# A change to a kernel

A Trainium2 kernel in Tile. Each change is traced through the code before it is run; then its result is given, and at the end why.

## The inputs

From the reference program:

~~~python
kernel_name = 'mk_conv_preact_d2_conv_nchw512_ad2af8'
~~~

The reference program's inputs, by name, type and shape:

~~~text
x: float32 [8, 512, 32, 32]
L0_conv_cv1_w: float32 [512, 512, 1, 1]
L0_conv_cv1_bn: float32 [4, 512]
L0_conv_cv2_w: float32 [512, 1024, 1, 1]
L0_conv_cv2_bn: float32 [4, 512]
L0_conv_m_cv1_w: float32 [2, 256, 256, 3, 3]
L0_conv_m_cv1_bn: float32 [2, 4, 256]
L0_conv_m_qkv_w: float32 [2, 768, 256, 1, 1]
L0_conv_m_rw: float32 [2, 1, 4, 64, 1, 32]
L0_conv_m_rh: float32 [2, 1, 4, 64, 32, 1]
L0_conv_m_cv2_w: float32 [2, 256, 256, 1, 1]
L0_conv_m_cv2_bn: float32 [2, 4, 256]
L1_conv_dw_w: float32 [512, 1, 3, 3]
L1_conv_dw_b: float32 [512]
L1_conv_bn1_g: float32 [512]
L1_conv_bn1_b: float32 [512]
L1_conv_bn1_m: float32 [512]
L1_conv_bn1_v: float32 [512]
L1_conv_pw_w: float32 [512, 512, 1, 1]
L1_conv_pw_b: float32 [512]
L1_conv_bn2_g: float32 [512]
L1_conv_bn2_b: float32 [512]
L1_conv_bn2_m: float32 [512]
L1_conv_bn2_v: float32 [512]
~~~

## The kernel

This version passes the check below. Parts that the changes do not touch are left out, as marked.

~~~python
from contextlib import ExitStack
import concourse.bass as bass
import concourse.tile as tile
from concourse import mybir
from concourse._compat import with_exitstack
from concourse.masks import make_identity
F32 = mybir.dt.float32
AF = mybir.ActivationFunctionType
ALU = mybir.AluOpType
AX = mybir.AxisListType
P = 128
B, C, F = 8, 512, 32
HW = F * F
KC = C // P
C2 = 256
HEADS, HD = 4, 64
GROUP = 16
NBN = 24
BN0, BN1, BN2, BN3, BN4, BN5 = 0, 4, 8, 12, 16, 20
V_BN, V_AB, V_DW, V_RW, V_RH = 0, 96, 104, 140, 268
V_N = 396
LIMIT = 1e20
PITCH = F // 4 + 1
NWORK = 10
NRING = 4
@with_exitstack
def fast_kernel(
# ... lines 28 to 40 left out
):
    nc = tc.nc
    const = ctx.enter_context(tc.tile_pool(name="const", bufs=1))
    workp = ctx.enter_context(tc.tile_pool(name="work", bufs=NWORK))
    ringp = ctx.enter_context(tc.tile_pool(name="ring", bufs=NRING))
    dram = ctx.enter_context(tc.tile_pool(name="dram", bufs=1, space=bass.MemoryType.DRAM))
    small = ctx.enter_context(tc.tile_pool(name="small", bufs=4))
    ps_big = ctx.enter_context(tc.tile_pool(name="ps_big", bufs=2, space=bass.MemoryType.PSUM))
    ps_acc = ctx.enter_context(tc.tile_pool(name="ps_acc", bufs=3, space=bass.MemoryType.PSUM))
    ps_mm = ctx.enter_context(tc.tile_pool(name="ps_mm", bufs=1, space=bass.MemoryType.PSUM))
    def const_tile(shape, name):
        return const.tile(shape, F32, tag=name, name=name)
    def work_tile(name):
        return workp.tile([P, HW], F32, tag="work", name=name)
    def big_tile(name):
        return ps_big.tile([P, 2, 512], F32, tag="big", name=name)
    def bank_tile(name):
        return ps_acc.tile([P, 512], F32, tag="acc", name=name)
    pt = [const_tile([P, HW], f"pt{c}") for c in range(KC)]
    xt = [const_tile([P, HW], f"xt{c}") for c in range(KC)]
    h_all = const_tile([P, KC, HW], "ht")
    ht = [h_all[:, c, :] for c in range(KC)]
    def load_chunk(dst, b, c):
        nc.sync.dma_start(dst[c], x[b, c * P : (c + 1) * P, :])
    def load(dst, b):
        for c in range(KC):
            load_chunk(dst, b, c)
    load(pt, 0)
    v_sb = const_tile([P, V_N], "v_sb")
# ... lines 70 to 73 left out
    nc.scalar.dma_start(w1_sb, w1)
    wm2_sb = const_tile([P, 2, 2, C2], "wm2_sb")
    wpw_sb = const_tile([P, KC, C], "wpw_sb")
    y0 = const_tile([P, 2, HW], "y0")
    yp = [const_tile([P, 4, 2, F, PITCH], f"yp{l}") for l in range(2)]
    z = const_tile([P, 2, HW], "z")
    qy = const_tile([P, 2, HW], "qy")
    kr = const_tile([P, 2, HW], "kr")
    vt = const_tile([P, HW // P, C2], "vt")
    u_dram = [
        [dram.tile([P, 2, 3, 2, P], F32, tag=f"u{l}_{i}", name=f"u{l}") for i in range(6)]
        for l in range(2)
    ]
    raw = [[t.rearrange("p a b -> p (a b)")[:, : 6 * C2] for t in (qy, kr, vt)]]
    spare = h_all.rearrange("p a b -> p (a b)")
    raw.append([spare[:, i * 6 * C2 : (i + 1) * 6 * C2] for i in (0, 1, 0)])
    def load_raw(l, dy):
        nc.sync.dma_start(raw[l][dy], wm1[:, l, 3 * dy : 3 * dy + 3])
    for dy in range(3):
        load_raw(0, dy)
    ones = const_tile([P, HD], "ones")
    nc.gpsimd.memset(ones, 1.0)
# ... lines 96 to 101 left out
    bn = v_sb[:, V_BN : V_BN + 4 * NBN].rearrange("p (f n) -> p f n", n=NBN)
    sc = const_tile([P, NBN], "sc")
    bi = const_tile([P, NBN], "bi")
    nc.vector.tensor_scalar(sc[:, :BN4], bn[:, 3, :BN4], 1e-3, None, ALU.add)
    nc.vector.tensor_scalar(sc[:, BN4:], bn[:, 3, BN4:], 1e-5, None, ALU.add)
    nc.gpsimd.tensor_tensor(sc, sc, mhalf, ALU.pow)
    nc.vector.tensor_tensor(sc, sc, bn[:, 0, :], ALU.mult)
    nc.vector.tensor_tensor(bi, bn[:, 2, :], sc, ALU.mult)
    nc.vector.tensor_tensor(bi, bn[:, 1, :], bi, ALU.subtract)
    ab = const_tile([P, 8], "ab")
    nc.vector.tensor_tensor(ab, v_sb[:, V_AB : V_AB + 8], sc[:, BN4:], ALU.mult)
    nc.vector.tensor_tensor(bi[:, BN4:], bi[:, BN4:], ab, ALU.add)
    sc6 = const_tile([P, 4], "sc6")
    nc.vector.tensor_scalar(sc6, sc[:, BN2 : BN2 + 4], -1.0 / 6.0, None, ALU.mult)
    dw = v_sb[:, V_DW : V_DW + 9 * KC].rearrange("p (c t) -> p c t", t=9)
    rw = v_sb[:, V_RW : V_RW + 4 * F].rearrange("p (l m w) -> p l m w", l=2, w=F)
    rh = v_sb[:, V_RH : V_RH + 4 * F].rearrange("p (l m h) -> p l m h", l=2, h=F)
    def act(o, i, func, n):
        nc.scalar.activation(o, i, func, bias=bi[:, n : n + 1], scale=sc[:, n : n + 1])
    def img(ap):
        return ap.rearrange("p (h w) -> p h w", w=F)
    def flat(ps):
        return ps.rearrange("p n f -> p (n f)")
    def by_phase(ap):
        return ap.rearrange("p (h t r) -> p r h t", t=F // 4, r=4)
    def phases(ap):
        return ap.rearrange("p (r h t) -> p r h t", h=F, t=F // 4)
    def rows(ap):
        return ap.rearrange("p (q t) -> p q t", t=F // 4)
    def inner(t, m):
        return t[:, :, m, :, : F // 4]
    def kc2(ap):
        return ap.rearrange("p (m c) -> p m c", m=2)
    def pump(bg, n=1):
        for _ in range(min(n, len(bg))):
            bg.pop(0)()
    PAIRS = ((1, 2), (3, 4), (0, 5))
    def transform_weights(l, dy):
        g = [kc2(raw[l][dy][:, 2 * C2 * t : 2 * C2 * (t + 1)]) for t in range(3)]
        tt, stt = nc.vector.tensor_tensor, nc.vector.scalar_tensor_tensor
        def halves(t):
            return kc2(t[:, : 2 * C2]), kc2(t[:, 2 * C2 :])
        def store(j, t):
            for m in range(2):
                src = t.rearrange("p (i m k o) -> p i m k o", i=2, m=2, k=2)[:, :, m]
                for i in range(2):
                    nc.sync.dma_start(u_dram[l][3 * m + j][:, i, dy], src[:, i])
        def pair0():
            t, (a, _) = work_tile("ustage"), halves(work_tile("wtmp"))
            p, q = halves(t)
            tt(a, g[0], g[2], ALU.add)
            tt(p, a, g[1], ALU.add)
            tt(q, a, g[1], ALU.subtract)
            store(0, t)
        def pair1():
            t, (b, _) = work_tile("ustage"), halves(work_tile("wtmp"))
            p, q = halves(t)
            stt(b, g[2], 4.0, g[0], ALU.mult, ALU.add)
            stt(p, g[1], 2.0, b, ALU.mult, ALU.add)
            stt(q, g[1], -2.0, b, ALU.mult, ALU.add)
            store(1, t)
        def pair2():
            t = work_tile("ustage")
            p, q = halves(t)
            nc.vector.tensor_scalar(p, g[0], 1.5, None, ALU.mult)
            nc.vector.tensor_scalar(q, g[2], 6.0, None, ALU.mult)
            store(2, t)
        return [pair0, pair1, pair2]
    def ring_sources():
        for b in range(B):
            for l in range(2):
                for i in range(6):
                    yield u_dram[l][i].rearrange("p a b c d -> p (a b c d)"), 1536
                yield wqkv[:, l].rearrange("p k o -> p (k o)"), 1536
            for m in range(KC):
                yield w2[:, :, m * P : (m + 1) * P], 1024
    sources = list(ring_sources())
    ring = []
    held = [len(sources) - 7, 0]
    def ring_load(n=1):
        for _ in range(n):
            if len(sources) <= held[0]:
                held[1] += bool(held[0])
                continue
            src = sources.pop(0)
            t = ringp.tile([P, 1536], F32, tag="ring", name="wring")
            o = t[:, : src[1]]
            if src[1] == 1024:
                o = o.rearrange("p (k o) -> p k o", o=P)
            nc.sync.dma_start(o, src[0])
            ring.append(t)
    class Weights:
        def __enter__(self):
            return ring.pop(0)
        def __exit__(self, *_):
            ring_load()
    def group_norm(src, dst, chunks):
        n = len(chunks)
        mv = small.tile([P, n, 2], F32, tag=f"mv{n}", name="mv", bufs=2)
        gm, rs, nb = (
            small.tile([P, n], F32, tag=f"{t}{n}", name=t, bufs=2) for t in ("gm", "rs", "nb")
        )
        def stats(i, c):
            st = small.tile([P, 2, 6], F32, tag="st", name="st")
            for h in range(2):
                nc.vector.bn_stats(st[:, h, :], src[c][:, h * 512 : (h + 1) * 512])
            nc.vector.bn_aggr(mv[:, i, :], st)
        def groups():
            pm = ps_mm.tile([P, 512], F32, tag="mm", name="pm")
            nc.tensor.matmul(pm[:, :n], g_sb, mv[:, :, 0], start=True, stop=True)
            nc.vector.tensor_copy(gm, pm[:, :n])
            d = small.tile([P, n], F32, tag=f"d{n}", name="d", bufs=2)
            nc.vector.tensor_tensor(d, mv[:, :, 0], gm, ALU.subtract)
            nc.vector.tensor_tensor(d, d, d, ALU.mult)
            nc.vector.tensor_tensor(d, d, mv[:, :, 1], ALU.add)
            pv = ps_mm.tile([P, 512], F32, tag="mm", name="pv")
            nc.tensor.matmul(pv[:, :n], g_sb, d, start=True, stop=True)
            nc.vector.tensor_scalar(rs, pv[:, :n], 1e-5, None, ALU.add)
            nc.gpsimd.tensor_tensor(rs, rs, mhalf[:, :n], ALU.pow)
            nc.vector.scalar_tensor_tensor(nb, gm, -1.0, rs, ALU.mult, ALU.mult)
        def apply(i, c):
            nc.scalar.activation(
                dst(c), src[c], AF.Identity, bias=nb[:, i : i + 1], scale=rs[:, i : i + 1]
            )
        work = [lambda i=i, c=c: stats(i, c) for i, c in enumerate(chunks)]
        work.append(groups)
        work += [lambda i=i, c=c: apply(i, c) for i, c in enumerate(chunks)]
        return work
    def layer1_front():
        norm = {}
        def normed(c):
            norm[c] = work_tile("xn")
            return norm[c]
        gn = [group_norm(xt, normed, chunks) for chunks in ((0, 1), (2, 3))]
        work = [gn[0][0], gn[0][1], gn[0][2]]
        for c in range(KC):
            def tap(t, c=c):
                dst, src = img(ht[c]), img(norm[c])
                dy, dx = t // 3 - 1, t % 3 - 1
                o = dst[:, max(0, -dy) : F - max(0, dy), max(0, -dx) : F - max(0, dx)]
                i = src[:, max(0, dy) : F - max(0, -dy), max(0, dx) : F - max(0, -dx)]
                nc.vector.scalar_tensor_tensor(o, i, dw[:, c, t : t + 1], o, ALU.mult, ALU.add)
            def first(c=c):
                nc.vector.tensor_scalar(ht[c], norm[c], dw[:, c, 4:5], None, ALU.mult)
            def last(c=c):
                norm.pop(c)
                act(ht[c], ht[c], AF.Relu, BN4 + c)
                keep = small.tile([P, 1], F32, tag="keep", name="keep")
                nc.vector.tensor_reduce(keep, ht[c], AX.X, ALU.max)
                nc.vector.tensor_scalar(keep, keep, 4.0, None, ALU.is_ge)
                nc.gpsimd.tensor_scalar(ht[c], ht[c], keep, 1.0, ALU.mult, ALU.mult)
# ... lines 253 to 256 left out
            if c == 0:
                work.append(gn[1][0])
            if c == 1:
                work += [gn[1][1], gn[1][2]]
        return work
    def layer1_back(b):
        box = {}
        def half(m, n):
            ps = bank_tile("ps_pw")
            for k in range(KC):
                nc.tensor.matmul(
                    ps,
                    wpw_sb[:, k, m * P : (m + 1) * P],
                    ht[k][:, n * 512 : (n + 1) * 512],
                    start=(k == 0),
                    stop=(k == KC - 1),
                )
            if n == 0:
                box[m] = work_tile("pw")
            w = box[m]
            act(w[:, n * 512 : (n + 1) * 512], ps, AF.Relu, BN5 + m)
            if n == 0:
                return
            keep = small.tile([P, 1], F32, tag="keep2", name="keep2")
            nc.vector.tensor_reduce(keep, w, AX.X, ALU.max)
            nc.vector.tensor_scalar(keep, keep, 1e-3, None, ALU.is_ge)
            nc.vector.scalar_tensor_tensor(xt[m], w, keep, xt[m], ALU.mult, ALU.add)
            nc.sync.dma_start(out[b, m * P : (m + 1) * P, :], xt[m])
        return [lambda m=m, n=n: half(m, n) for m in range(KC) for n in range(2)]
    def cv1(bg, per):
        for m in (2, 3):
            ps = big_tile("ps_cv1")
            for k in range(KC):
                for n in range(2):
                    nc.tensor.matmul(
                        ps[:, n, :],
                        w1_sb[:, k, m * P : (m + 1) * P],
                        pt[k][:, n * 512 : (n + 1) * 512],
                        start=(k == 0),
                        stop=(k == KC - 1),
                    )
            act(inner(yp[0], m - 2), by_phase(flat(ps)), AF.Silu, BN0 + m)
            pump(bg, per)
        def half(m, n):
            ps = bank_tile("ps_y0")
            for k in range(KC):
                nc.tensor.matmul(
                    ps,
                    w1_sb[:, k, m * P : (m + 1) * P],
                    pt[k][:, n * 512 : (n + 1) * 512],
                    start=(k == 0),
                    stop=(k == KC - 1),
                )
            dst = phases(y0[:, m, :])[:, :, n * 16 : n * 16 + 16]
            act(dst, by_phase(ps), AF.Silu, BN0 + m)
        return [lambda m=m, n=n: half(m, n) for m in range(2) for n in range(2)]
    def conv3(l, bg, per):
        yf = yp[l].rearrange("p r k h t -> p (r k h t)")
        def tap(r, off):
            n = 2 * F * PITCH
            a = yf[:, r * n + off : (r + 1) * n + off]
            return a.rearrange("p (q t) -> p q t", t=PITCH)[:, :, : F // 4]
        d = [tap(3, -1), tap(0, 0), tap(1, 0), tap(2, 0), tap(3, 0), tap(0, 1)]
        pairs = [work_tile("v") for _ in PAIRS]
        def plane(p):
            i = [p in pair for pair in PAIRS].index(True)
            h = PAIRS[i].index(p)
            return pairs[i][:, h * 512 : (h + 1) * 512]
        def temps():
            t = work_tile("vtmp")
            return rows(t[:, :512]), rows(t[:, 512:])
        tt, stt = nc.vector.tensor_tensor, nc.vector.scalar_tensor_tensor
        a, b = temps()
        stt(a, d[2], -4.0, d[4], ALU.mult, ALU.add)
        stt(b, d[1], -4.0, d[3], ALU.mult, ALU.add)
        tt(rows(plane(1)), a, b, ALU.add)
        tt(rows(plane(2)), a, b, ALU.subtract)
        c, e = temps()
        tt(c, d[4], d[2], ALU.subtract)
        tt(e, d[3], d[1], ALU.subtract)
        stt(rows(plane(3)), e, 2.0, c, ALU.mult, ALU.add)
        stt(rows(plane(4)), e, -2.0, c, ALU.mult, ALU.add)
        g, h = temps()
        tt(g, d[0], d[2], ALU.subtract)
        tt(h, d[5], d[3], ALU.subtract)
        stt(rows(plane(0)), g, 4.0, c, ALU.mult, ALU.add)
        stt(rows(plane(5)), e, -4.0, h, ALU.mult, ALU.add)
        n8 = F // 4
        for m in range(2):
            ps = big_tile("ps_c3")
            pc = bank_tile("ps_c3e")
            banks = {1: (ps[:, 0, :], 0), 2: (ps[:, 1, :], 0), 3: (ps[:, 0, :], 1)}
            banks |= {4: (ps[:, 1, :], 1), 0: (pc, 0), 5: (pc, 1)}
            for pair in PAIRS:
                with Weights() as wt:
                    u = wt.rearrange("p (i y k o) -> p i y k o", i=2, y=3, k=2)
                    for pi, p in enumerate(pair):
                        bank, half = banks[p]
                        o = bank[:, half * 256 : (half + 1) * 256]
                        v = plane(p)
                        taps = [(1, 0), (1, 1), (0, 0), (0, 1), (2, 0), (2, 1)]
                        for i, (dy, k) in enumerate(taps):
                            to, of = max(0, 1 - dy) * n8, max(0, dy - 1) * n8
                            n = 256 - to - of
                            nc.tensor.matmul(
                                o[:, to : to + n],
                                u[:, pi, dy, k, :],
                                v[:, k * 256 + of : k * 256 + of + n],
                                start=(i == 0),
                                stop=(i == 5),
                            )
                        pump(bg, per)
            cb = work_tile("cb")[:, :512]
            nc.scalar.copy(cb, ps[:, 1, :])
            sd, y = work_tile("sd"), work_tile("y")
            tt(sd[:, :512], ps[:, 0, :], cb, ALU.add)
            tt(sd[:, 512:], ps[:, 0, :], cb, ALU.subtract)
            su, uu, dd, vv = (sd[:, i * 256 : (i + 1) * 256] for i in range(4))
            y4 = y.rearrange("p (r n) -> p r n", r=4)
            stt(y4[:, 0], uu, -0.25, su, ALU.mult, ALU.add)
            stt(y4[:, 3], vv, -2.0, dd, ALU.mult, ALU.add)
            ends = y4[:, 0:4:3]
            tt(ends, ends, pc.rearrange("p (r n) -> p r n", r=2), ALU.subtract)
            stt(y4[:, 1], vv, -0.5, dd, ALU.mult, ALU.add)
            tt(y4[:, 2], su, uu, ALU.subtract)
            n = 2 * l + m
            nc.scalar.activation(
                z[:, m, :],
                y,
                AF.Silu,
                bias=bi[:, BN2 + n : BN2 + n + 1],
                scale=sc6[:, n : n + 1],
            )
    def qkv(l, bg, per):
        with Weights() as wt:
            w = wt.rearrange("p (k o) -> p k o", k=2)
            def products(ms):
                tiles = [big_tile("ps_qk") for _ in ms]
                for k in range(2):
                    for m, ps in zip(ms, tiles):
                        for n in range(2):
                            nc.tensor.matmul(
                                ps[:, n, :],
                                w[:, k, m * P : (m + 1) * P],
                                z[:, k, n * 512 : (n + 1) * 512],
                                start=(k == 0),
                                stop=(k == 1),
                            )
                return tiles
            for m, ps in enumerate(products((2, 3))):
                kk = phases(kr[:, m, :])
                full = [P, 4, F, F // 4]
                col = rw[:, l, m, :].rearrange("p (t r) -> p r t", r=4)
                row = rh[:, l, m, :].unsqueeze(1).unsqueeze(3)
                nc.vector.tensor_tensor(
                    kk, phases(flat(ps)), col.unsqueeze(2).to_broadcast(full), ALU.add
                )
                nc.gpsimd.tensor_tensor(kk, kk, row.to_broadcast(full), ALU.add)
                pump(bg, per)
            for g in range(2):
                ps = ps_big.tile([P, 4, C2], F32, tag="big", name="ps_v")
                for j in range(4):
                    jt = 4 * g + j
                    for k in range(2):
                        nc.tensor.matmul(
                            ps[:, j, :],
                            z[:, k, jt * P : (jt + 1) * P],
                            w[:, k, 2 * C2 : 3 * C2],
                            start=(k == 0),
                            stop=(k == 1),
                        )
                nc.scalar.copy(vt[:, 4 * g : 4 * g + 4, :], ps)
                pump(bg, per)
            for m in range(2):
                (ps,) = products((m,))
                nc.scalar.copy(qy[:, m, :], flat(ps))
                pump(bg, per)
    def attention(fill):
        last = HW // P - 1
        steps = [(m, ih, jt) for m in range(2) for ih in range(2) for jt in range(HW // P)]
        es, sm, accs, rs = {}, {}, {}, {}
        quarters = [(r, c) for c in range(2) for r in range(2)]
        def half(r):
            return slice(r * HD, (r + 1) * HD)
        def scores(s):
            m, ih, jt = steps[s]
            ps = big_tile("ps_s")
            for a, c in quarters:
                j = jt * P + c * HD
                nc.tensor.matmul(
                    ps[half(c), a, :],
                    kr[half(a), m, j : j + HD],
# ... lines 449 to 481 left out
        def sums(s):
            m, ih, _ = steps[s]
            dn = ps_mm.tile([P, 512], F32, tag="mm", name="ps_dn")
            t = sm.pop((m, ih))
            for a in range(2):
                nc.tensor.matmul(dn[half(a), :], ones, t[:, a, :], start=True, stop=True)
            n = rng_used[0]
            rng_used[0] += 2
            r = rs[s] = work_tile("r")
            nc.scalar.activation(r[:, 512:], dn, AF.Copy, accum_out=rng[:, n : n + 1])
            nc.vector.reciprocal(r[:, :512], r[:, 512:])
            return n
        def scale(s, n):
            m, ih, _ = steps[s]
            r = rs.pop(s)
            zz = z[:, m, ih * 512 : (ih + 1) * 512]
            nc.vector.tensor_tensor(zz, zz, r[:, :512], ALU.mult)
            nc.scalar.activation(
                r[:, 512:], r[:, :512], AF.Copy, accum_out=rng[:, n + 1 : n + 2]
            )
        done = []
        for s in range(len(steps) + 2):
            if s < len(steps):
                scores(s)
            if s >= 2:
                values(s - 2)
            if s >= 4 and s - 4 < len(steps) and steps[s - 4][2] == last:
                done.append((s - 4, sums(s - 4)))
            if done and s - done[0][0] >= 8:
                scale(*done.pop(0))
        for d in done:
            scale(*d)
        pump(fill)
        s = len(steps) - 1
        n = sums(s)
        scale(s, n)
        pump(fill)
    def cv2m(l):
        for n in range(2):
            for m in range(2):
                ps = bank_tile("ps_m2")
                for k in range(2):
                    nc.tensor.matmul(
                        ps,
                        wm2_sb[:, l, k, m * P : (m + 1) * P],
                        z[:, k, n * 512 : (n + 1) * 512],
                        start=(k == 0),
                        stop=(k == 1),
                    )
                t = work_tile("m2")[:, :512]
                act(t, ps, AF.Silu, BN3 + 2 * l + m)
                r = slice(2 * n, 2 * n + 2)
                dst = inner(yp[1], m) if l == 0 else phases(qy[:, m, :])
                nc.vector.tensor_tensor(dst[:, r], phases(t), inner(yp[l], m)[:, r], ALU.add)
    def cv2(bg, per):
        def rhs(k, n):
            i, m = k // 2, k % 2
            if i in (1, 2):
                return yp[i - 1][:, 2 * n : 2 * n + 2, m, :, : F // 4]
            return (y0 if i == 0 else qy)[:, m, n * 512 : (n + 1) * 512]
        for m in range(KC):
            ps = big_tile("ps_cv2")
            with Weights() as wt:
                w = wt[:, : 2 * KC * P].rearrange("p (k o) -> p k o", o=P)
                for k in range(2 * KC):
                    for n in range(2):
                        nc.tensor.matmul(
                            ps[:, n, :],
                            w[:, k, :],
# ... lines 551 to 553 left out
                        )
            t = work_tile("c2")
            act(by_phase(t), phases(flat(ps)), AF.Silu, BN1 + m)
            nc.vector.tensor_tensor(xt[m], t, xt[m], ALU.add)
            pump(bg, per[m])
    gn = group_norm(pt, lambda c: pt[c], range(KC))
    pump(gn, len(gn))
    for dy in range(3):
        work = transform_weights(0, dy)
        pump(work, 3)
    ring_load(NRING)
    nc.sync.dma_start(wm2_sb, wm2)
    nc.sync.dma_start(wpw_sb, wpw)
    back = []
    front = [lambda: load_raw(1, 0), lambda: load_raw(1, 1)] + transform_weights(1, 0)
    front += [lambda: load_raw(1, 2)] + transform_weights(1, 1) + transform_weights(1, 2)
    for b in range(B):
        y0_work = cv1(front, 6 if b else 0)
        pump(y0_work, 2)
        conv3(0, front, 1)
        pump(front, len(front))
        if b == 0:
            held[0] = 0
            ring_load(held[1])
        qkv(0, [], 0)
        attention(y0_work)
        cv2m(0)
        pump(back, 2)
        if b + 1 < B:
            load(pt, b + 1)
            front = group_norm(pt, lambda c: pt[c], range(KC))
        conv3(1, [], 0)
        qkv(1, front, 2)
        pump(front, len(front))
        pump(back, 4)
        for c in range(KC - 1):
            load_chunk(xt, b, c)
        attention(back)
        load_chunk(xt, b, KC - 1)
        cv2m(1)
        front = layer1_front()
        cv2(front, (1, 12, 11, 4))
        back = layer1_back(b)
    pump(front, len(front))
    pump(back, len(back))
    nc.vector.tensor_scalar(rng, rng, LIMIT, None, ALU.is_lt)
    oks = small.tile([P, 1], F32, tag="oks", name="oks", bufs=1)
    nc.vector.tensor_reduce(oks, rng, AX.X, ALU.min)
    pk = ps_mm.tile([P, 512], F32, tag="mm", name="pk")
    nc.tensor.matmul(pk[:1, :1], oks, ones[:, :1], start=True, stop=True)
    nc.vector.tensor_scalar(flag, pk[:1, :1], P - 0.5, None, ALU.is_lt)
@with_exitstack
def general_kernel(
# ... lines 607 to 618 left out
):
    nc = tc.nc
    const = ctx.enter_context(tc.tile_pool(name="g_const", bufs=1))
    epool = ctx.enter_context(tc.tile_pool(name="g_epool", bufs=2))
    accp = ctx.enter_context(tc.tile_pool(name="g_accp", bufs=1))
    small = ctx.enter_context(tc.tile_pool(name="g_small", bufs=4))
    ps_big = ctx.enter_context(tc.tile_pool(name="gps_big", bufs=2, space=bass.MemoryType.PSUM))
    ps_t = ctx.enter_context(tc.tile_pool(name="gps_t", bufs=2, space=bass.MemoryType.PSUM))
    ps_mm = ctx.enter_context(tc.tile_pool(name="gps_mm", bufs=2, space=bass.MemoryType.PSUM))
    def const_tile(shape, name):
        return const.tile(shape, F32, tag=name, name=name)
    pt = [const_tile([P, HW], f"pt{c}") for c in range(KC)]
    xt = [const_tile([P, HW], f"xt{c}") for c in range(KC)]
    def load(dst, b):
        for c in range(KC):
            nc.sync.dma_start(dst[c], x[bass.ds(b, 1), c * P : (c + 1) * P, :].rearrange("o c n -> (o c) n"))
    v_sb = const_tile([P, V_N], "v_sb")
    nc.scalar.dma_start(v_sb, vecs)
# ... lines 637 to 640 left out
    wm1_sb = const_tile([P, 2, 9, 2, 2, P], "wm1_sb")
    wqkv_sb = const_tile([P, 2, 2, 3 * C2], "wqkv_sb")
    wm2_sb = const_tile([P, 2, 2, C2], "wm2_sb")
    w2_sb = const_tile([P, 2 * KC, C], "w2_sb")
# ... lines 645 to 660 left out
    qy = const_tile([P, 2, HW], "qy")
    kr = const_tile([P, 2, HW], "kr")
    vt = const_tile([P, HW // P, C2], "vt")
    at = [const_tile([P, 4, 512], f"at{i}") for i in range(2)]
    bn = v_sb[:, V_BN : V_BN + 4 * NBN].rearrange("p (f n) -> p f n", n=NBN)
    sc = const_tile([P, NBN], "sc")
# ... lines 667 to 673 left out
    ab = const_tile([P, 8], "ab")
# ... lines 675 to 679 left out
    def act(o, i, func, n):
        nc.scalar.activation(o, i, func, bias=bi[:, n : n + 1], scale=sc[:, n : n + 1])
    def img(ap):
        return ap.rearrange("p (h w) -> p h w", w=F)
    def flat(ps):
        return ps.rearrange("p n f -> p (n f)")
    def inner(t, m):
        return t[:, m, 1 : F + 1, 1 : F + 1]
    def group_norm(src, dst):
        mv = small.tile([P, KC, 2], F32, tag="mv", name="mv", bufs=2)
        gm = small.tile([P, KC], F32, tag="gm", name="gm", bufs=2)
        rs = small.tile([P, KC], F32, tag="rs", name="rs", bufs=2)
        def stats(c):
            st = small.tile([P, 2, 6], F32, tag="st", name="st")
            for n in range(2):
                nc.vector.bn_stats(st[:, n, :], src[c][:, n * 512 : (n + 1) * 512])
            nc.vector.bn_aggr(mv[:, c, :], st)
        def groups():
            pm = ps_mm.tile([P, 512], F32, tag="mm", name="pm")
            nc.tensor.matmul(pm[:, :KC], g_sb, mv[:, :, 0], start=True, stop=True)
            nc.vector.tensor_copy(gm, pm[:, :KC])
            d = small.tile([P, KC], F32, tag="d", name="d", bufs=2)
            nc.vector.tensor_tensor(d, mv[:, :, 0], gm, ALU.subtract)
            nc.vector.tensor_tensor(d, d, d, ALU.mult)
            nc.vector.tensor_tensor(d, d, mv[:, :, 1], ALU.add)
            pv = ps_mm.tile([P, 512], F32, tag="mm", name="pv")
            nc.tensor.matmul(pv[:, :KC], g_sb, d, start=True, stop=True)
            nc.vector.tensor_scalar(rs, pv[:, :KC], 1e-5, None, ALU.add)
            nc.gpsimd.tensor_tensor(rs, rs, mhalf[:, :KC], ALU.pow)
        def apply(c):
            nc.vector.tensor_scalar(
                dst[c], src[c], gm[:, c : c + 1], rs[:, c : c + 1], ALU.subtract, ALU.mult
            )
        work = [lambda c=c: stats(c) for c in range(KC)]
        work.append(groups)
        work += [lambda c=c: apply(c) for c in range(KC)]
        return work
    def layer1_front():
        work = group_norm(xt, pt)
        for c in range(KC):
            src = img(pt[c])
            acc = accp.tile([P, HW], F32, tag="acc", name="acc")
            dst = img(acc)
            def tap(t, c=c, src=src, dst=dst):
                dy, dx = t // 3 - 1, t % 3 - 1
                o = dst[:, max(0, -dy) : F - max(0, dy), max(0, -dx) : F - max(0, dx)]
                i = src[:, max(0, dy) : F - max(0, -dy), max(0, dx) : F - max(0, -dx)]
                nc.vector.scalar_tensor_tensor(o, i, dw[:, c, t : t + 1], o, ALU.mult, ALU.add)
            def first(c=c, acc=acc):
                nc.vector.tensor_scalar(acc, pt[c], dw[:, c, 4:5], None, ALU.mult)
            def last(c=c, acc=acc):
                act(pt[c], acc, AF.Relu, BN4 + c)
                keep = small.tile([P, 1], F32, tag="keep", name="keep")
                nc.vector.tensor_reduce(keep, pt[c], AX.X, ALU.max)
                nc.vector.tensor_scalar(keep, keep, 4.0, None, ALU.is_ge)
                nc.gpsimd.tensor_scalar(pt[c], pt[c], keep, 1.0, ALU.mult, ALU.mult)
# ... lines 736 to 739 left out
    def layer1_back(b):
        for m in range(KC):
            ps = ps_big.tile([P, 2, 512], F32, tag="big", name="gps_pw")
# ... lines 743 to 752 left out
            keep = small.tile([P, 1], F32, tag="keep2", name="keep2")
# ... lines 754 to 757 left out
    def cv1():
        for m in (2, 3, 0, 1):
            ps = ps_big.tile([P, 2, 512], F32, tag="big", name="gps_cv1")
            for k in range(KC):
                for n in range(2):
                    nc.tensor.matmul(
                        ps[:, n, :],
                        w1_sb[:, k, m * P : (m + 1) * P],
                        pt[k][:, n * 512 : (n + 1) * 512],
                        start=(k == 0),
                        stop=(k == KC - 1),
                    )
            if m < 2:
                act(y0[:, m, :], flat(ps), AF.Silu, BN0 + m)
            else:
                act(inner(yp[0], m - 2), img(flat(ps)), AF.Silu, BN0 + m)
    def conv3(l):
        src = yp[l]
        for m in range(2):
            ps = ps_big.tile([P, 2, 512], F32, tag="big", name="gps_c3")
            for i in range(18):
                t, k = i // 2, i % 2
                dy, dx = t // 3, t % 3
                for n in range(2):
                    nc.tensor.matmul(
                        ps[:, n, :],
                        wm1_sb[:, l, t, m, k, :],
                        src[:, k, dy + 16 * n : dy + 16 * n + 16, dx : dx + F],
                        start=(i == 0),
                        stop=(i == 17),
                    )
            act(z[:, m, :], flat(ps), AF.Silu, BN2 + 2 * l + m)
    def qkv(l):
        for m in range(4):
            ps = ps_big.tile([P, 2, 512], F32, tag="big", name="gps_qk")
            for k in range(2):
                for n in range(2):
                    nc.tensor.matmul(
                        ps[:, n, :],
                        wqkv_sb[:, l, k, m * P : (m + 1) * P],
                        z[:, k, n * 512 : (n + 1) * 512],
                        start=(k == 0),
                        stop=(k == 1),
                    )
            if m < 2:
                nc.scalar.activation(qy[:, m, :], flat(ps), AF.Copy, scale=HD ** -0.5)
            else:
                kk = img(kr[:, m - 2, :])
                nc.vector.tensor_tensor(
                    kk,
                    img(flat(ps)),
                    rw[:, l, m - 2, :].unsqueeze(1).to_broadcast([P, F, F]),
                    ALU.add,
                )
                nc.gpsimd.tensor_tensor(
                    kk, kk, rh[:, l, m - 2, :].unsqueeze(2).to_broadcast([P, F, F]), ALU.add
                )
        for g in range(2):
            ps = ps_big.tile([P, 4, C2], F32, tag="big", name="gps_v")
            for j in range(4):
                jt = 4 * g + j
                for k in range(2):
                    nc.tensor.matmul(
                        ps[:, j, :],
                        z[:, k, jt * P : (jt + 1) * P],
                        wqkv_sb[:, l, k, 2 * C2 : 3 * C2],
                        start=(k == 0),
                        stop=(k == 1),
                    )
            nc.scalar.copy(vt[:, 4 * g : 4 * g + 4, :], ps)
    def attention(work):
        steps = [(h, ib, it) for h in range(HEADS) for ib in range(2) for it in range(4)]
        work = list(work)
        per = -(-len(work) // len(steps)) if work else 0
        probs = {}
        def scores(s):
            h, ib, it = steps[s]
            r0, m, i0 = (h % 2) * HD, h // 2, ib * 512 + it * P
            ps = ps_big.tile([P, 2, 512], F32, tag="big", name="gps_s")
# ... lines 837 to 844 left out
            nmax = small.tile([P, 1], F32, tag="nmax", name="nmax")
            nc.vector.tensor_reduce(nmax, flat(ps), AX.X, ALU.max, negate=True)
            e = epool.tile([P, HW], F32, tag="e", name="e")
            den = small.tile([P, 1], F32, tag="den", name="den")
# ... lines 849 to 852 left out
        def transposes(s):
            it = steps[s][2]
            e = probs.pop(s)
            for half in range(2):
                pt_ = ps_t.tile([P, 4, P], F32, tag="t", name="gps_tr")
# ... lines 858 to 865 left out
        def values(s):
            h, ib, _ = steps[s]
            r0, m = (h % 2) * HD, h // 2
            pv = ps_mm.tile([P, 512], F32, tag="mm", name="gps_av")
# ... lines 870 to 889 left out
    def cv2m(l):
        for m in range(2):
            ps = ps_big.tile([P, 2, 512], F32, tag="big", name="gps_m2")
            for k in range(2):
                for n in range(2):
                    nc.tensor.matmul(
                        ps[:, n, :],
                        wm2_sb[:, l, k, m * P : (m + 1) * P],
                        z[:, k, n * 512 : (n + 1) * 512],
                        start=(k == 0),
                        stop=(k == 1),
                    )
            act(flat(ps), flat(ps), AF.Silu, BN3 + 2 * l + m)
            dst = inner(yp[1], m) if l == 0 else img(qy[:, m, :])
            nc.vector.tensor_tensor(dst, img(flat(ps)), inner(yp[l], m), ALU.add)
    def cv2():
        def rhs(k, n):
            i, m = k // 2, k % 2
            if i in (1, 2):
                return yp[i - 1][:, m, 1 + 16 * n : 17 + 16 * n, 1 : F + 1]
            return (y0 if i == 0 else qy)[:, m, n * 512 : (n + 1) * 512]
        for m in range(KC):
            ps = ps_big.tile([P, 2, 512], F32, tag="big", name="gps_cv2")
# ... lines 913 to 938 left out
def conv_stack_kernel(tc, *args):
    nc = tc.nc
    with tc.tile_pool(name="flagp", bufs=1) as flagp:
        flag = flagp.tile([1, 1], mybir.dt.int32, tag="flag", name="flag")
        fast_kernel(tc, flag, *args)
        again = nc.values_load(flag[0:1, 0:1], min_val=0, max_val=1)
        with tc.If(again > 0):
            general_kernel(tc, *args)
def kernel(**inputs):
# ... lines 948 to 953 left out
    def chunks(v):
        v = v.reshape(v.shape[:-1] + (-1, P))
        return np.moveaxis(v, -1, 0)
    def by_input(w):
        w = np.swapaxes(w, -1, -2)
        w = w.reshape(w.shape[:-2] + (-1, P, w.shape[-1]))
        return np.ascontiguousarray(np.moveaxis(w, -2, 0))
    def cols(v):
        return v.reshape(P, -1)
# ... lines 963 to 993 left out
    for name, v in arrays.items():
        maps[f"in_{name}"] = v
        args.append(nc.dram_tensor(f"in_{name}", v.shape, F32, kind="ExternalInput").ap())
    args.append(nc.dram_tensor("out_0", (B, C, HW), F32, kind="ExternalOutput").ap())
# ... lines 998 to 1002 left out
~~~

## The check

Each version is built for the chip and then run in the instruction-level simulator with its race detector on. The run must end, and the outputs must be finite and agree with the reference within bounds. A version can fail by a data race, a semaphore race, a deadlock, NaN or inf, wrong values, a read of memory that it has not written, or a refusal by the build. The simulator fills memory that was never written with NaN and refuses most reads of bytes that still belong to an earlier tile. Tile gives a tile its slot at its first write; tiles of one tag take their slots in the order in which the code first writes them, while other ready work may be reordered; a deadlock over slots is found when the kernel is built.

## Change 1, to the kernel above

~~~diff
--- before.py
+++ after.py
@@ -21,7 +21,7 @@
 V_N = 396
 LIMIT = 1e20
 PITCH = F // 4 + 1
-NWORK = 10
+NWORK = 11
 NRING = 4
 @with_exitstack
 def fast_kernel(
@@ -57,7 +57,8 @@
     def bank_tile(name):
         return ps_acc.tile([P, 512], F32, tag="acc", name=name)
     pt = [const_tile([P, HW], f"pt{c}") for c in range(KC)]
-    xt = [const_tile([P, HW], f"xt{c}") for c in range(KC)]
+    x_all = const_tile([P, KC, HW], "xt")
+    xt = [x_all[:, c, :] for c in range(KC)]
     h_all = const_tile([P, KC, HW], "ht")
     ht = [h_all[:, c, :] for c in range(KC)]
     def load_chunk(dst, b, c):
@@ -81,12 +82,13 @@
     kr = const_tile([P, 2, HW], "kr")
     vt = const_tile([P, HW // P, C2], "vt")
     u_dram = [
-        [dram.tile([P, 2, 3, 2, P], F32, tag=f"u{l}_{i}", name=f"u{l}") for i in range(6)]
+        [dram.tile([P, 2, 4, 2, P], F32, tag=f"u{l}_{i}", name=f"u{l}") for i in range(6)]
         for l in range(2)
     ]
     raw = [[t.rearrange("p a b -> p (a b)")[:, : 6 * C2] for t in (qy, kr, vt)]]
     spare = h_all.rearrange("p a b -> p (a b)")
-    raw.append([spare[:, i * 6 * C2 : (i + 1) * 6 * C2] for i in (0, 1, 0)])
+    raw.append([spare[:, i * 6 * C2 : (i + 1) * 6 * C2] for i in range(2)])
+    raw[1].append(x_all.rearrange("p a b -> p (a b)")[:, : 6 * C2])
     def load_raw(l, dy):
         nc.sync.dma_start(raw[l][dy], wm1[:, l, 3 * dy : 3 * dy + 3])
     for dy in range(3):
@@ -111,8 +113,8 @@
     ab = const_tile([P, 8], "ab")
     nc.vector.tensor_tensor(ab, v_sb[:, V_AB : V_AB + 8], sc[:, BN4:], ALU.mult)
     nc.vector.tensor_tensor(bi[:, BN4:], bi[:, BN4:], ab, ALU.add)
-    sc6 = const_tile([P, 4], "sc6")
-    nc.vector.tensor_scalar(sc6, sc[:, BN2 : BN2 + 4], -1.0 / 6.0, None, ALU.mult)
+    sc12 = const_tile([P, 4], "sc12")
+    nc.vector.tensor_scalar(sc12, sc[:, BN2 : BN2 + 4], -1.0 / 12.0, None, ALU.mult)
     dw = v_sb[:, V_DW : V_DW + 9 * KC].rearrange("p (c t) -> p c t", t=9)
     rw = v_sb[:, V_RW : V_RW + 4 * F].rearrange("p (l m w) -> p l m w", l=2, w=F)
     rh = v_sb[:, V_RH : V_RH + 4 * F].rearrange("p (l m h) -> p l m h", l=2, h=F)
@@ -136,42 +138,56 @@
         for _ in range(min(n, len(bg))):
             bg.pop(0)()
     PAIRS = ((1, 2), (3, 4), (0, 5))
-    def transform_weights(l, dy):
-        g = [kc2(raw[l][dy][:, 2 * C2 * t : 2 * C2 * (t + 1)]) for t in range(3)]
+    def transform_weights(l):
         tt, stt = nc.vector.tensor_tensor, nc.vector.scalar_tensor_tensor
+        planes = {}
         def halves(t):
             return kc2(t[:, : 2 * C2]), kc2(t[:, 2 * C2 :])
-        def store(j, t):
+        def along_rows(j, dy):
+            g = [kc2(raw[l][dy][:, 2 * C2 * t : 2 * C2 * (t + 1)]) for t in range(3)]
+            t = planes[j, dy] = work_tile("uplane")
+            p, q = halves(t)
+            if j == 2:
+                nc.scalar.mul(p, g[0], 1.5)
+                nc.scalar.mul(q, g[2], 6.0)
+                return
+            a, _ = halves(work_tile("wtmp"))
+            if j == 0:
+                tt(a, g[0], g[2], ALU.add)
+                tt(p, a, g[1], ALU.add)
+                tt(q, a, g[1], ALU.subtract)
+            else:
+                stt(a, g[2], 4.0, g[0], ALU.mult, ALU.add)
+                stt(p, g[1], 2.0, a, ALU.mult, ALU.add)
+                stt(q, g[1], -2.0, a, ALU.mult, ALU.add)
+        def store(j, c, t):
             for m in range(2):
-                src = t.rearrange("p (i m k o) -> p i m k o", i=2, m=2, k=2)[:, :, m]
-                for i in range(2):
-                    nc.sync.dma_start(u_dram[l][3 * m + j][:, i, dy], src[:, i])
-        def pair0():
-            t, (a, _) = work_tile("ustage"), halves(work_tile("wtmp"))
-            p, q = halves(t)
-            tt(a, g[0], g[2], ALU.add)
-            tt(p, a, g[1], ALU.add)
-            tt(q, a, g[1], ALU.subtract)
-            store(0, t)
-        def pair1():
-            t, (b, _) = work_tile("ustage"), halves(work_tile("wtmp"))
-            p, q = halves(t)
-            stt(b, g[2], 4.0, g[0], ALU.mult, ALU.add)
-            stt(p, g[1], 2.0, b, ALU.mult, ALU.add)
-            stt(q, g[1], -2.0, b, ALU.mult, ALU.add)
-            store(1, t)
-        def pair2():
-            t = work_tile("ustage")
-            p, q = halves(t)
-            nc.vector.tensor_scalar(p, g[0], 1.5, None, ALU.mult)
-            nc.vector.tensor_scalar(q, g[2], 6.0, None, ALU.mult)
-            store(2, t)
-        return [pair0, pair1, pair2]
+                src = t.rearrange("p (i m x) -> p i m x", i=2, m=2)[:, :, m]
+                dst = u_dram[l][2 * j + m][:, :, c].rearrange("p i k o -> p i (k o)")
+                nc.sync.dma_start(dst, src)
+        def inner_rows(j):
+            t = work_tile("ucomp")
+            tt(t, planes[j, 0], planes[j, 2], ALU.add)
+            u = work_tile("ucomp")
+            tt(u, t, planes[j, 1], ALU.add)
+            store(j, 1, u)
+            tt(t, t, planes[j, 1], ALU.subtract)
+            store(j, 2, t)
+        def outer_rows(j):
+            for c, dy in ((0, 0), (3, 2)):
+                t = planes.pop((j, dy))
+                nc.scalar.mul(t, t, 2.0)
+                store(j, c, t)
+        work = []
+        for j in range(3):
+            work += [lambda j=j, dy=dy: along_rows(j, dy) for dy in range(3)]
+            work += [lambda j=j: inner_rows(j), lambda j=j: outer_rows(j)]
+        return work
     def ring_sources():
         for b in range(B):
             for l in range(2):
                 for i in range(6):
-                    yield u_dram[l][i].rearrange("p a b c d -> p (a b c d)"), 1536
+                    yield u_dram[l][i].rearrange("p a b c d -> p (a b c d)"), 2048
                 yield wqkv[:, l].rearrange("p k o -> p (k o)"), 1536
             for m in range(KC):
                 yield w2[:, :, m * P : (m + 1) * P], 1024
@@ -184,7 +200,7 @@
                 held[1] += bool(held[0])
                 continue
             src = sources.pop(0)
-            t = ringp.tile([P, 1536], F32, tag="ring", name="wring")
+            t = ringp.tile([P, 2048], F32, tag="ring", name="wring")
             o = t[:, : src[1]]
             if src[1] == 1024:
                 o = o.rearrange("p (k o) -> p k o", o=P)
@@ -310,86 +326,124 @@
             dst = phases(y0[:, m, :])[:, :, n * 16 : n * 16 + 16]
             act(dst, by_phase(ps), AF.Silu, BN0 + m)
         return [lambda m=m, n=n: half(m, n) for m in range(2) for n in range(2)]
-    def conv3(l, bg, per):
+    def conv3(l, fill):
         yf = yp[l].rearrange("p r k h t -> p (r k h t)")
+        tt, stt = nc.vector.tensor_tensor, nc.vector.scalar_tensor_tensor
+        n8 = F // 4
         def tap(r, off):
             n = 2 * F * PITCH
             a = yf[:, r * n + off : (r + 1) * n + off]
-            return a.rearrange("p (q t) -> p q t", t=PITCH)[:, :, : F // 4]
+            return a.rearrange("p (q t) -> p q t", t=PITCH)[:, :, :n8]
         d = [tap(3, -1), tap(0, 0), tap(1, 0), tap(2, 0), tap(3, 0), tap(0, 1)]
-        pairs = [work_tile("v") for _ in PAIRS]
-        def plane(p):
-            i = [p in pair for pair in PAIRS].index(True)
-            h = PAIRS[i].index(p)
-            return pairs[i][:, h * 512 : (h + 1) * 512]
+        keep = {}
         def temps():
             t = work_tile("vtmp")
             return rows(t[:, :512]), rows(t[:, 512:])
-        tt, stt = nc.vector.tensor_tensor, nc.vector.scalar_tensor_tensor
-        a, b = temps()
-        stt(a, d[2], -4.0, d[4], ALU.mult, ALU.add)
-        stt(b, d[1], -4.0, d[3], ALU.mult, ALU.add)
-        tt(rows(plane(1)), a, b, ALU.add)
-        tt(rows(plane(2)), a, b, ALU.subtract)
-        c, e = temps()
-        tt(c, d[4], d[2], ALU.subtract)
-        tt(e, d[3], d[1], ALU.subtract)
-        stt(rows(plane(3)), e, 2.0, c, ALU.mult, ALU.add)
-        stt(rows(plane(4)), e, -2.0, c, ALU.mult, ALU.add)
-        g, h = temps()
-        tt(g, d[0], d[2], ALU.subtract)
-        tt(h, d[5], d[3], ALU.subtract)
-        stt(rows(plane(0)), g, 4.0, c, ALU.mult, ALU.add)
-        stt(rows(plane(5)), e, -4.0, h, ALU.mult, ALU.add)
-        n8 = F // 4
+        comps = [t.rearrange("p a b -> p (a b)") for t in (kr, vt, qy)]
+        def component(j, c):
+            return comps[j][:, c * 512 : (c + 1) * 512]
+        def along_rows(j):
+            pair = work_tile("v")
+            p, q = rows(pair[:, :512]), rows(pair[:, 512:])
+            if j == 0:
+                a, b = temps()
+                stt(a, d[2], -4.0, d[4], ALU.mult, ALU.add)
+                stt(b, d[1], -4.0, d[3], ALU.mult, ALU.add)
+                tt(p, a, b, ALU.add)
+                tt(q, a, b, ALU.subtract)
+            elif j == 1:
+                c, e = keep["ce"] = temps()
+                tt(c, d[4], d[2], ALU.subtract)
+                tt(e, d[3], d[1], ALU.subtract)
+                stt(p, e, 2.0, c, ALU.mult, ALU.add)
+                stt(q, e, -2.0, c, ALU.mult, ALU.add)
+            else:
+                c, e = keep.pop("ce")
+                g, h = temps()
+                tt(g, d[0], d[2], ALU.subtract)
+                tt(h, d[5], d[3], ALU.subtract)
+                stt(p, g, 4.0, c, ALU.mult, ALU.add)
+                stt(q, e, -4.0, h, ALU.mult, ALU.add)
+            return pair
+        def across_rows(j, pair):
+            x = pair.rearrange("p (q i y t) -> p q i y t", q=4, y=2, t=n8)
+            o = [component(j, c).rearrange("p (q i t) -> p q i t", q=4, t=n8) for c in range(4)]
+            tt(o[1], x[:, :, :, 0], x[:, :, :, 1], ALU.add)
+            tt(o[2], x[:, :, :, 1], x[:, :, :, 0], ALU.subtract)
+            last = F // 2 - 1
+            tt(o[0][:, :, 1:], x[:, :, :last, 1], x[:, :, 1:, 1], ALU.subtract)
+            nc.scalar.mul(o[0][:, :, 0], x[:, :, 0, 1], -1.0)
+            tt(o[3][:, :, :last], x[:, :, :last, 0], x[:, :, 1:, 0], ALU.subtract)
+            nc.scalar.copy(o[3][:, :, last], x[:, :, last, 0])
+        def products(j):
+            ps = big_tile("ps_c3")
+            place = {1: 0, 0: 1, 2: 2, 3: 3}
+            with Weights() as wt:
+                u = wt.rearrange("p (i c k o) -> p i c k o", i=2, c=4, k=2)
+                for c in (1, 2, 0, 3):
+                    for i in range(2):
+                        at = place[c] * 256 + i * P
+                        for k in range(2):
+                            nc.tensor.matmul(
+                                flat(ps)[:, at : at + P],
+                                u[:, i, c, k, :],
+                                component(j, c)[:, (2 * i + k) * P : (2 * i + k + 1) * P],
+                                start=(k == 0),
+                                stop=(k == 1),
+                            )
+            return [rows(flat(ps)[:, place[c] * 256 : (place[c] + 1) * 256]) for c in range(4)]
+        def rows_back(ms, dst):
+            c1 = rows(work_tile("c1")[:, :256])
+            nc.scalar.copy(c1, ms[1])
+            o = dst.rearrange("p (q y t) -> p q y t", y=2, t=n8)
+            even, odd = o[:, :, 0], o[:, :, 1]
+            tt(even, ms[2], c1, ALU.add)
+            tt(odd, c1, ms[2], ALU.subtract)
+            tt(even, ms[0], even, ALU.add)
+            tt(odd, odd, ms[3], ALU.subtract)
+        across_rows(0, along_rows(0))
+        across_rows(1, along_rows(1))
+        inner_planes = [work_tile("mid") for _ in range(2)]
+        outer_planes = [work_tile("mid") for _ in range(2)]
         for m in range(2):
-            ps = big_tile("ps_c3")
-            pc = bank_tile("ps_c3e")
-            banks = {1: (ps[:, 0, :], 0), 2: (ps[:, 1, :], 0), 3: (ps[:, 0, :], 1)}
-            banks |= {4: (ps[:, 1, :], 1), 0: (pc, 0), 5: (pc, 1)}
-            for pair in PAIRS:
-                with Weights() as wt:
-                    u = wt.rearrange("p (i y k o) -> p i y k o", i=2, y=3, k=2)
-                    for pi, p in enumerate(pair):
-                        bank, half = banks[p]
-                        o = bank[:, half * 256 : (half + 1) * 256]
-                        v = plane(p)
-                        taps = [(1, 0), (1, 1), (0, 0), (0, 1), (2, 0), (2, 1)]
-                        for i, (dy, k) in enumerate(taps):
-                            to, of = max(0, 1 - dy) * n8, max(0, dy - 1) * n8
-                            n = 256 - to - of
-                            nc.tensor.matmul(
-                                o[:, to : to + n],
-                                u[:, pi, dy, k, :],
-                                v[:, k * 256 + of : k * 256 + of + n],
-                                start=(i == 0),
-                                stop=(i == 5),
-                            )
-                        pump(bg, per)
-            cb = work_tile("cb")[:, :512]
-            nc.scalar.copy(cb, ps[:, 1, :])
+            rows_back(products(0), inner_planes[m][:, :512])
+        across_rows(2, along_rows(2))
+        ys = []
+        for m in range(2):
+            rows_back(products(1), inner_planes[m][:, 512:])
+            ab = inner_planes[m].rearrange("p (j i n) -> p j i n", j=2, i=2)
             sd, y = work_tile("sd"), work_tile("y")
-            tt(sd[:, :512], ps[:, 0, :], cb, ALU.add)
-            tt(sd[:, 512:], ps[:, 0, :], cb, ALU.subtract)
+            tt(sd[:, :512].rearrange("p (j n) -> p j n", j=2), ab[:, :, 0], ab[:, :, 1], ALU.add)
+            tt(
+                sd[:, 512:].rearrange("p (j n) -> p j n", j=2),
+                ab[:, :, 0],
+                ab[:, :, 1],
+                ALU.subtract,
+            )
             su, uu, dd, vv = (sd[:, i * 256 : (i + 1) * 256] for i in range(4))
             y4 = y.rearrange("p (r n) -> p r n", r=4)
             stt(y4[:, 0], uu, -0.25, su, ALU.mult, ALU.add)
             stt(y4[:, 3], vv, -2.0, dd, ALU.mult, ALU.add)
-            ends = y4[:, 0:4:3]
-            tt(ends, ends, pc.rearrange("p (r n) -> p r n", r=2), ALU.subtract)
             stt(y4[:, 1], vv, -0.5, dd, ALU.mult, ALU.add)
             tt(y4[:, 2], su, uu, ALU.subtract)
+            ys.append(y)
+        for m in range(2):
+            pc = outer_planes[m][:, :512]
+            rows_back(products(2), pc)
+            ends = ys[m].rearrange("p (r n) -> p r n", r=4)[:, 0:4:3]
+            tt(ends, ends, pc.rearrange("p (r n) -> p r n", r=2), ALU.subtract)
             n = 2 * l + m
             nc.scalar.activation(
                 z[:, m, :],
-                y,
+                ys[m],
                 AF.Silu,
                 bias=bi[:, BN2 + n : BN2 + n + 1],
-                scale=sc6[:, n : n + 1],
+                scale=sc12[:, n : n + 1],
             )
+        pump(fill, 2)
     def qkv(l, bg, per):
         with Weights() as wt:
-            w = wt.rearrange("p (k o) -> p k o", k=2)
+            w = wt[:, : 6 * C2].rearrange("p (k o) -> p k o", k=2)
             def products(ms):
                 tiles = [big_tile("ps_qk") for _ in ms]
                 for k in range(2):
@@ -558,34 +612,34 @@
             pump(bg, per[m])
     gn = group_norm(pt, lambda c: pt[c], range(KC))
     pump(gn, len(gn))
-    for dy in range(3):
-        work = transform_weights(0, dy)
-        pump(work, 3)
+    work = transform_weights(0)
+    pump(work, len(work))
     ring_load(NRING)
     nc.sync.dma_start(wm2_sb, wm2)
     nc.sync.dma_start(wpw_sb, wpw)
-    back = []
-    front = [lambda: load_raw(1, 0), lambda: load_raw(1, 1)] + transform_weights(1, 0)
-    front += [lambda: load_raw(1, 2)] + transform_weights(1, 1) + transform_weights(1, 2)
+    back, front = [], []
     for b in range(B):
-        y0_work = cv1(front, 6 if b else 0)
+        y0_work = cv1(front, 5)
         pump(y0_work, 2)
-        conv3(0, front, 1)
-        pump(front, len(front))
+        conv3(0, y0_work)
         if b == 0:
+            for dy in range(3):
+                load_raw(1, dy)
+            work = transform_weights(1)
+            pump(work, len(work))
             held[0] = 0
             ring_load(held[1])
-        qkv(0, [], 0)
-        attention(y0_work)
+        qkv(0, front, 2)
+        pump(front, len(front))
+        attention(back)
         cv2m(0)
         pump(back, 2)
+        conv3(1, back)
         if b + 1 < B:
             load(pt, b + 1)
             front = group_norm(pt, lambda c: pt[c], range(KC))
-        conv3(1, [], 0)
         qkv(1, front, 2)
         pump(front, len(front))
-        pump(back, 4)
         for c in range(KC - 1):
             load_chunk(xt, b, c)
         attention(back)
~~~

### Trace

1. The diff, hunk by hunk.
 - `NWORK` goes from 10 to 11, adding one 4 KiB slot.
 - `xt` becomes four views of one const tile `x_all`.
 - `u_dram` tiles grow to `[P, 2, 4, 2, P]`. `raw[1][2]` moves from `h_all` to `x_all`.
 - `sc6` becomes `sc12`, with -1/12.
 - `transform_weights` takes `l` alone and adds a transform over dy.
 - Ring tiles grow to 2048 columns.
 - `conv3` is rewritten: components live in `kr`, `vt`, `qy`; work names are `v`, `vtmp`, `c1`, `mid`, `sd`, `y`; PSUM is tag `big` only.
 - `qkv` slices `wt` to 1536 columns.
 - The main loop moves the `front`, `back` and `y0_work` pumps, and the layer-1 weight transform.

2. Space, in bytes per partition.
 - `pt`, `xt`, `ht` take 49152; `w1_sb` 8192 (from its use as KC x 512), `wm2_sb` 4096, `wpw_sb` 8192, `y0` 8192. `yp` is 2 x 9216 = 18432, and `z`, `qy`, `kr`, `vt` take 32768. That is 129024.
 - `v_sb` is 1584; `ones`, `sc`, `bi`, `ab`, `sc12` and the evident `g_sb`, `mhalf` add about 1.1 KB: near 131712.
 - Work is 11 x 4096 = 45056, and ring 4 x 8192 = 32768: 209536.
 - `rng` needs 8 columns per attention, 16 attentions, so 512. `small`, with 32-byte padding, is about 1184. The total is about 211232.
 - The Trainium skill's SBUF page gives 224 - 16, about 208 KiB. Roughly 1.6 KB remains. Some const lines are left out, so this fits on the printed lines with a thin margin.

3. Do the weight components match the row algorithm? `inner_rows` stores g0+g2+g1 at c=1 and g0+g2-g1 at c=2. `outer_rows` stores 2*g0 at c=0 and 2*g2 at c=3. F(2,3) halves the inner pair, so everything is scaled by 2, and 1/6 becomes 1/12. The in-place `tt(t, t, planes[j, 1], ALU.subtract)` follows the read of `t` for `u`. `outer_rows` doubles a plane only after `inner_rows` has read it; Tile tracks both write-after-read pairs. The signs and the factor agree.

4. Store layout. A plane has 1024 columns: i=2, m=2, x=256. `src` is `[P, 2, 256]`, and `u_dram[l][2*j+m][:, :, c]` flattens to `[P, 2, 256]`, with k and o adjacent. The read view is `p (i c k o)`, the same order, of 2*4*2*128 = 2048. All four c are written for each j and m, so the ring load reads nothing unwritten.

5. Input components. `pair` splits as q=4, i=16, y=2, t=8 = 1024. With output rows 2q and 2q+1, data rows are 2q-1 to 2q+2. o[0] is row(2q-1) minus row(2q+1). Trip q=0 has a zero halo, closed by `nc.scalar.mul(..., -1.0)`; a middle q=7 is row 13 minus row 15. o[3] is row 2q minus row 2q+2; the last q=15 is row 30 alone, closed by `nc.scalar.copy`. o[1] and o[2] cover every q. Each component is 4*16*8 = 512 and the fourth ends at 2048, the exact size of `kr`, `vt` and `qy`. No column is left unwritten.

6. PSUM bits. In `products`, place puts c=1, 0 in bank 0 and c=2, 3 in bank 1, with 128-column groups. Does a later `start` erase an earlier group? The Trainium skill's PSUM page says `first_mm` clears bits of the whole bank, not data. Each group issues k=0 then k=1 before the next starts, so no open sum is lost. The largest index is 3*256+128+128 = 1024, and no matmul crosses a bank.

7. Back transform. `rows_back` forms even = m0+m1+m2 and odd = m1-m2-m3, the required forms. c1 is copied to SBUF first, so each vector instruction has one PSUM input, as the PSUM page demands. `ab` gives planes 1 and 3 at i=0, and 2 and 4 at i=1, so `su`, `uu`, `dd`, `vv` keep their meaning. Planes 0 and 5 are subtracted from `y4` rows 0 and 3 later; rows 1 and 2 never needed them.

8. Ring order. The six products run j-major then m, matching `2 * j + m`. At b=0, four loads precede. Exits 1 to 3 load sources 5 to 7, and exits 4 to 6 find the hold and set `held[1]` to 3. One entry, wqkv, remains. After `transform_weights(1)`, `ring_load(3)` fills the ring to four. No layer-1 plane is loaded before its stores are traced.

9. Aliasing. Does `conv3(1)` destroy a live `qy`? attention(0) has read `qy`, `kr` and `vt` earlier in program order, and `cv2m(0)` writes `yp[1]`. cv2 reads `qy` before the next `conv3(0)` writes it. At b=0, `raw[1]` lies in `h_all` and `x_all`; `load_chunk(xt, 0, c)` and `layer1_front` come later. Tile orders these overlaps on the same tiles.

10. Does any `xt` load precede its residual update? `back` holds eight halves. The printed end of attention pumps two, `pump(back, 2)` two, and `conv3(1, back)` two: m=0 to 2 are complete before chunks 0 to 2 load. The second attention's two printed pumps finish m=3 before `load_chunk(xt, b, KC - 1)`. More pumps in the left-out part would only be earlier. `y0_work` runs two before and two inside `conv3(0)`, ahead of `load(pt, b + 1)`. `pump(front, len(front))` completes `ht` before `attention(back)` reads it.

11. Slots of tag `work`. The early calls for `outer_planes` take no slot until first write. Peak in `conv3` is at `along_rows(2)`: two inner `mid`, `ce`, `gh`, `v`, which is five. In the tail it is two `y`, one outer `mid` and `c1`, which is four. Pending `xn` tiles from `front`, at most a few across `conv3(0)`, still fit 11. The weight transform holds three planes plus two. No circular wait appears. `ps_c3e` is gone, so tag `acc` has less demand.

12. Nothing traced fails. The riskiest new access is the component reuse of `qy`, `kr` and `vt`; the program order of `attention(back)`, `cv2m(0)`, `conv3(1, back)` closes it. Remaining doubt is the thin SBUF margin and left-out attention lines. The forecast is a pass.

Verdict before the run: it passes the check (chance of passing: 83 in 100).

### Result

The version passed the check.

## Why change 1 passed

A near version read memory that it had not written, or went out of bounds:

~~~text
RuntimeError: Attempt to read data for sbuf tensor wring_411 (id: 80) accessed memory that's potentially conflicting with
  - wring_266 (line 203, id: 64)
~~~

From that version to this one:

~~~diff
--- before.py
+++ after.py
@@ -444,5 +444,5 @@
     def qkv(l, bg, per):
         with Weights() as wt:
-            w = wt.rearrange("p (k o) -> p k o", k=2)
+            w = wt[:, : 6 * C2].rearrange("p (k o) -> p k o", k=2)
             def products(ms):
                 tiles = [big_tile("ps_qk") for _ in ms]
~~~

The easiest place to break is the wider ring. `ringp.tile([P, 2048], ...)` now serves every source, but the wqkv source still fills only `o = t[:, : src[1]]`, 1536 columns. The changed line `w = wt[:, : 6 * C2].rearrange("p (k o) -> p k o", k=2)` keeps o = 768, so the second k half starts at 768 and the view ends at 1536, exactly what was loaded.

The near version splits all 2048 columns, so o = 1024. Its k=1 key reads take 1280 to 1535: loaded, but the wrong weights. Its k=1 value read `w[:, k, 2 * C2 : 3 * C2]` takes 1536 to 1791, which no load of that tile wrote and which the slot's earlier tile did. That is likely the refused read; the message names `wring_411` and `wring_266`, not the instruction. In the kernel before the change the tile was 1536 wide, so the unsliced view was right.

The rule, from the message and the stated check: most reads of bytes that still belong to an earlier tile are refused. The other narrow source, w2, is guarded by `wt[:, : 2 * KC * P]`, 1024 columns. The new u planes fill all 2048.

On a chip. No chip run of this version is shown, and a pass in the simulator leaves that open.

The trace in hindsight. The forecast was right. Step 5 writes q for the row-pair index that the code calls i: the q axis in `across_rows` has only four values, so its q=7 and q=15 are values of i. The gap is one of cover: step 1 lists "`qkv` slices `wt` to 1536 columns", yet no later step tests it against the 2048-column tile, and that is where the near version failed. Step 4 recounts only the u planes: 2*4*2*128 = 2048, correct. Steps 5, 7, 9 and 10 carry the algorithm and the order of reuse, and they hold when recounted.

Step 2 rests in part on left-out const lines; its printed sum, 211232 of about 208 KiB, recounts, and the build settles that it fits. Step 10 uses only the printed pumps of attention, and step 11 guesses "at most a few" pending `xn` tiles; the pass settles the slot question for the builder.

To carry over. When a change widens a tile shared by sources of different lengths, recompute every view that splits the whole tile: where the split fixes the outer count, as `k=2` does here, cut the narrower source's view to its loaded columns before `rearrange`; uncut, the stride moves and reads can pass the written end.
